# A change to a kernel

A Trainium2 kernel in raw Bass. Each change is traced through the code before it is run; then its result is given, and at the end why.

## The inputs

From the reference program:

~~~python
kernel_name = 'mk_seq_postln_d1_jaxref_r8_1ad984'
_drawn_inputs = setup_inputs
def setup_inputs(seed: int=0):
    np.random.seed(seed)
    _w = jnp.asarray
    def _L0_attn_setup():
        import jax, jax.numpy as jnp
        import numpy as np
        D_MODEL = 256
        N_HEADS = 32
        N_KV_HEADS = 8
        HEAD_DIM = D_MODEL // N_HEADS
        ROPE_BASE = 10000.0
        def _rope_cos_sin(seq_len, dtype):
            inv_freq = 1.0 / ROPE_BASE ** (jnp.arange(0, HEAD_DIM, 2, dtype=jnp.float32) / HEAD_DIM)
            t = jnp.arange(seq_len, dtype=jnp.float32)
            freqs = jnp.einsum('i,j->ij', t, inv_freq)
            emb = jnp.concatenate([freqs, freqs], axis=-1)
            return (jnp.cos(emb).astype(dtype), jnp.sin(emb).astype(dtype))
        def _rotate_half(x):
            x1, x2 = (x[..., :HEAD_DIM // 2], x[..., HEAD_DIM // 2:])
            return jnp.concatenate([-x2, x1], axis=-1)
        key = jax.random.key(seed)
        ks = jax.random.split(key, 5)
        B, S = (1, 256)
        x = jax.random.normal(ks[0], (B, S, D_MODEL), dtype=jnp.float32)
        sc = 1.0 / np.sqrt(D_MODEL)
        Wq = jax.random.normal(ks[1], (D_MODEL, D_MODEL), dtype=jnp.float32) * sc
        Wk = jax.random.normal(ks[2], (N_KV_HEADS * HEAD_DIM, D_MODEL), dtype=jnp.float32) * sc
        Wv = jax.random.normal(ks[3], (N_KV_HEADS * HEAD_DIM, D_MODEL), dtype=jnp.float32) * sc
        Wo = jax.random.normal(ks[4], (D_MODEL, D_MODEL), dtype=jnp.float32) * sc
        return {'x': x, 'Wq': Wq, 'Wk': Wk, 'Wv': Wv, 'Wo': Wo}
    _L0_attn_in = _L0_attn_setup()
    def _L0_ffn_setup():
        import jax, jax.numpy as jnp
        import numpy as np
        def _sparsify_2to4(h):
            B, S, I = h.shape
            g = h.reshape(B, S, I // 4, 4)
            a = jnp.abs(g)
            _, idx = jax.lax.top_k(a, 2)
            pos = jnp.arange(4)
            mask = (pos == idx[..., 0:1]) | (pos == idx[..., 1:2])
            return (g * mask.astype(g.dtype)).reshape(B, S, I)
        key = jax.random.key(seed)
        k1, k2, k3, k4 = jax.random.split(key, 4)
        B, S, H, I = (4, 256, 256, 1024)
        x = jax.random.normal(k1, (B, S, H), dtype=jnp.float32)
        w_gate = jax.random.normal(k2, (H, I), dtype=jnp.float32) / np.sqrt(H)
        w_up = jax.random.normal(k3, (H, I), dtype=jnp.float32) / np.sqrt(H)
        w_down = jax.random.normal(k4, (I, H), dtype=jnp.float32) / np.sqrt(I)
        return {'x': x, 'w_gate': w_gate, 'w_up': w_up, 'w_down': w_down}
    _L0_ffn_in = _L0_ffn_setup()
    _d = {'L0_attn_x': _L0_attn_in['x'], 'L0_attn_Wq': _L0_attn_in['Wq'], 'L0_attn_Wk': _L0_attn_in['Wk'], 'L0_attn_Wv': _L0_attn_in['Wv'], 'L0_attn_Wo': _L0_attn_in['Wo'], 'L0_ffn_w_gate': _L0_ffn_in['w_gate'], 'L0_ffn_w_up': _L0_ffn_in['w_up'], 'L0_ffn_w_down': _L0_ffn_in['w_down']}
    _x0 = _d['L0_attn_x']
    _d['L0_attn_x'] = jax.random.normal(jax.random.fold_in(jax.random.key(seed), 1), (8, 512, 256), dtype=_x0.dtype)
    del _x0
    return _d
def setup_inputs(seed=0):
    import zlib
    import numpy as np
    out = dict(_drawn_inputs(seed))
    spreads = {}
    factors = {}
    for name, (base, spread) in spreads.items():
        noise = np.random.default_rng([zlib.crc32(name.encode()), seed]).standard_normal(out[name].shape)
        drawn = base * np.exp(spread * noise) if base else spread * noise
        out[name] = jnp.asarray(drawn.astype(out[name].dtype))
    for name, factor in factors.items():
        out[name] = (out[name] * factor).astype(out[name].dtype)
    return out
~~~

## The kernel

This version passes the check below. Parts that the changes do not touch are left out, as marked.

~~~python
from contextlib import ExitStack
import numpy as np
import concourse.bass as bass
from concourse import mybir
F32 = mybir.dt.float32
BF16 = mybir.dt.bfloat16
ALU = mybir.AluOpType
ACT = mybir.ActivationFunctionType
AX = mybir.AxisListType
P = 128
B, S, D = 8, 512, 256
H, KV, HD = 32, 8, 8
I = 1024
TT = S // P
KC = D // P
QK = (H + KV) * HD
QKV = QK + KV * HD
GROUPS = H // 4
SLOTS = H
PARTS = 3
AUG = 96
# ... lines 22 to 24 left out
HALF = S // 2
WINDOW = (19, 3)
WO_AT, GU_AT, DN_AT = 0, 5, 17
# ... lines 28 to 37 left out
PT_ORDER = [(0, 0), (1, 0), (2, 0), (0, 2), (1, 2), (2, 2), (0, 1), (1, 1), (2, 1)]
LAG = {"A": 1, "M": 1, "B": 0, "F": -1}
ROPE_CHUNKS = ((0, P), (P, P), (2 * P, 32), (2 * P + 32, 32))
# ... lines 41 to 46 left out
class Batch:
    def __init__(self, first, r=None, stride=2):
        self.first, self.r, self.stride = first, r, stride
    def plus(self, n):
        return Batch(self.first + n, self.r, self.stride)
    @property
    def real(self):
        return self.r is not None or 0 <= self.first < B
    @property
    def parity(self):
        return self.first % 2
    def count(self, per, more):
        v = self.first * per + more
        return max(v, 0) if self.r is None else v + self.r * (self.stride * per)
    @property
    def index(self):
        return self.count(1, 0)
def mb_count(step, name):
    n = 0
    for stage in "AMBF":
        per = sum(1 for _, _, s in MB_USES if s == stage)
        b = step.plus(LAG[stage])
        n = n + (b.count(per, 0) if step.r is not None else per * min(max(b.first, 0), B))
    here = 0
    for _, use, stage in MB_USES:
        if step.plus(LAG[stage]).real:
            here += 1
        if use == name:
            return n + here
    raise KeyError(name)
class Unit:
    def __init__(self, batch, half):
        self.batch, self.half = batch, half
    @property
    def real(self):
        return self.batch.real
    def count(self, per, more):
        return self.batch.count(2 * per, per * self.half + more)
def units(step, slot):
    last, this = step.plus(-1), step
    for unit, at in ((Unit(last, 0), slot + SLOTS - WINDOW[0]), (Unit(last, 1), slot - WINDOW[1]),
                     (Unit(this, 0), slot - WINDOW[0])):
        if unit.real:
            yield unit, at
def ma_bank(name):
    return {"wo": 1, "dn": 0}[name] if name in ("wo", "dn") else (int(name[2:]) + 1) % 2
def ma_count(unit, name):
    at = {"wo": 0, "dn": 11}[name] if name in ("wo", "dn") else 2 + int(name[2:])
    v = unit.count(10, at)
    return v if unit.batch.r is not None else min(max(v, 1), 20 * B)
def ma_free(unit, name):
    v = ma_count(unit, name) - 2
    return v if unit.batch.r is not None else max(v, 0)
def steps(eng):
# ... lines 101 to 107 left out
def layer_kernel(nc, x, xT, wqkv, wo, wg, wu, wd, ident, cos, sin, out):
    nc.disable_value_cache = True
    with ExitStack() as ctx:
        def sb(name, shape, dt=F32):
            return ctx.enter_context(nc.sbuf_tensor(name, shape, dt))
        def ps(name, shape, dt=F32):
            return ctx.enter_context(nc.psum_tensor(name, shape, dt))
        def sem(name):
            return ctx.enter_context(nc.semaphore(name))
        wqkv_sb = sb("wqkv_sb", [P, KC, QKV])
# ... lines 118 to 120 left out
        wd_sb = sb("wd_sb", [P, 8, D])
        id_f = sb("id_f", [P, P])
        id_b = sb("id_b", [P, P], BF16)
        cos_sb = sb("cos_sb", [P, TT, HD])
        sin_sb = sb("sin_sb", [P, TT, HD])
        half_neg = sb("half_neg", [P, 2])
# ... lines 127 to 133 stand in the diff
        k_stack = [sb(f"k_stack{n}", [P, KV, S], BF16) for n in range(2)]
        v_aug = [sb(f"v_aug{n}", [P, TT, KV, 32]) for n in range(2)]
        row_max = sb("row_max", [P, 2, 2, H // 2])
        max_rest = sb("max_rest", [P, 2, H // 2])
        neg_part = sb("neg_part", [P, 2, PARTS, H // 2], BF16)
        neg_T = sb("neg_T", [PARTS * H // 2, 2, HALF], BF16)
# ... lines 140 to 143 left out
        feat_T = sb("feat_T", [P, KC, HALF])
# ... lines 145 to 149 left out
        gate = sb("gate", [P, 2, 256])
        hid = sb("hid", [P, 8, HALF])
        mag = sb("mag", [P, 4, 256])
        beats = sb("beats", [P, 6, 256], BF16)
        wins = sb("wins", [P, 4, 256], BF16)
        ps_m = ps("ps_m", [P, 2, 512])
        ps_s = ps("ps_s", [P, 2, 512])
        ps_o = ps("ps_o", [P, 512])
# ... lines 158 to 174 stand in the diff
        aug_in = [sem("aug_in0"), sem("aug_in1")]
        st_ready = sem("st_ready")
        exp_done = sem("exp_done")
        pv_done = sem("pv_done")
        oT_copied = sem("oT_copied")
        recip_made = sem("recip_made")
        summed = [sem("summed1"), sem("summed2")]
        stat_made = [sem("stat_made1"), sem("stat_made2")]
        var_made = [sem("var_made1"), sem("var_made2")]
        rstd_made = [sem("rstd_made1"), sem("rstd_made2")]
        ln_done = [sem("ln_done1"), sem("ln_done2")]
        tanh_done = sem("tanh_done")
        gate_made = sem("gate_made")
        mag_made = sem("mag_made")
        compared = sem("compared")
        wins_made = sem("wins_made")
        sparse_made = sem("sparse_made")
        rot_step = sem("rot_step")
        neg_step = sem("neg_step")
        wins_step = sem("wins_step")
        v_zeroed = sem("v_zeroed")
# ... lines 196 to 201 stand in the diff
            sp.dma_start(xT_sb[:], xT[0]).then_inc(xT_in, 16)
            for dst, src in ((id_f, ident), (cos_sb, cos), (sin_sb, sin)):
# ... lines 204 to 220 stand in the diff
                if store:
                    sp.wait_ge(ln_done[1], unit.count(2, 2))
                    sp.dma_start(dram, xr[:, sl, :]).then_inc(out_done, 16)
                else:
                    sp.wait_ge(out_done, unit.count(16, -16))
                    sp.dma_start(xr[:, sl, :], dram).then_inc(x_in, 16)
            def move_maxima(step, b, q):
                sp.wait_ge(mb_read, mb_count(step, f"mt{q}"))
                hf, hh = q // 2, q % 2
                sp.dma_start(q_stack[b.parity][AUG:AUG + 3, 16 * hh:16 * hh + 16, HALF * hf:HALF * hf + HALF],
                             neg_T[:, q % 2, :]).then_inc(aug_in[q % 2], 16)
            for step in steps(sp):
                bA, bM, bB, bF = (step.plus(LAG[s]) for s in "AMBF")
                if bF.real:
                    move_x(Unit(bF, 1), False)
                if bA.plus(1).real:
                    sp.wait_ge(mb_filled, mb_count(step, "qkv3"))
                    sp.dma_start(xT_sb[:], xT[bA.plus(1).index]).then_inc(xT_in, 16)
                if bB.real:
# ... lines 240 to 258 stand in the diff
                    move_x(Unit(bF, 1), True)
                if bM.real:
                    move_maxima(step, bM, 0)
            sp.wait_ge(out_done, 32 * B)
        @block.tensor
        def _(pe):
            pe.wait_ge(early_in, 16 * 4)
# ... lines 266 to 274 stand in the diff
            def key_scores(step, slot, i):
                b = step.plus(LAG["B"])
                g, pair, kt, hf = key_tile(slot, i)
                n = 4 * slot + i
                head = 4 * g + 2 * pair
# ... lines 280 to 287 stand in the diff
                if quad == 0:
                    pe.wait_ge(v_built, b.count(1, 1))
                if quad % 4 == 0:
                    pe.wait_ge(oT_copied, b.count(8, quad // 4))
                pe.wait_ge(exp_done, b.count(128, 4 * quad + 4))
                for i in range(4):
                    g, pair, kt, hf = key_tile(quad, i)
                    mm = nc.tensor.matmul(ps_o[32 * i:32 * i + 32, :], v_aug[b.parity][:, kt, g, :],
# ... lines 296 to 302 stand in the diff
                    for t in range(2):
                        for h in range(2):
                            mm = nc.tensor.transpose(mb[:, (2 * t + h) * P:(2 * t + h + 1) * P],
                                                     oT_sb[:, (2 * h + t) * P:(2 * h + t + 1) * P], id_f[:])
                elif name.startswith("oT"):
                    half = int(name[2:])
                    pe.wait_ge(mb_read, mb_count(step, "ott7" if half else "ott3"))
                    for kc in range(KC):
                        for t in range(2):
                            mm = nc.tensor.transpose(mb[:, (2 * kc + t) * P:(2 * kc + t + 1) * P],
                                                     o_sb[:, t, kc * P:(kc + 1) * P], id_f[:])
                elif name.startswith("xT"):
                    half = int(name[2:])
                    pe.wait_ge(ln_done[0], Unit(b, half).count(2, 2))
                    for kc in range(KC):
                        for t in range(2):
                            mm = nc.tensor.transpose(mb[:, (2 * kc + t) * P:(2 * kc + t + 1) * P],
                                                     xr[:, 2 * half + t, kc * P:(kc + 1) * P], id_f[:])
                elif name.startswith("qkv"):
# ... lines 322 to 333 stand in the diff
                        for tt in range(TT):
                            mm = nc.tensor.transpose(mb_b[0:w, k * S + tt * P:k * S + (tt + 1) * P],
                                                     part[:, i, tt, c * P:c * P + w], id_b[:])
                else:
                    q = int(name[2:])
                    pe.wait_ge(neg_made, b.count(4, q + 1))
                    pe.sem_inc(passed, 1)
                    for qt in range(2):
                        mm = nc.tensor.transpose(mb_b[0:PARTS * H // 2, qt * P:(qt + 1) * P],
                                                 neg_part[:, qt, :, :].rearrange("p a h -> p (a h)"), id_b[:])
                mm.then_inc(mb_filled, 1)
            def project(step, unit, i):
                t, kc = i // 2, i % 2
                if i == 0:
                    pe.wait_ge(weights_in, 16 * 4)
                    pe.wait_ge(ma_read, ma_free(unit, "wo"))
                    pe.wait_ge(mb_read, mb_count(step, f"oT{unit.half}"))
                mm = nc.tensor.matmul(ma[:, ma_bank("wo"), t * D:(t + 1) * D], feat_T[:, kc, t * P:(t + 1) * P],
                                      wo_sb[:, kc, :], start=(kc == 0), stop=(kc == KC - 1))
                if i == 3:
                    mm.then_inc(ma_filled, 1)
            def gate_up(step, unit, f, i):
                kc = i % 2
                if i == 0:
                    pe.wait_ge(ma_read, ma_free(unit, f"gu{f}"))
                if f == 0 and i == 0:
                    pe.wait_ge(mb_read, mb_count(step, f"xT{unit.half}"))
                mm = nc.tensor.matmul(ma[:, ma_bank(f"gu{f}"), (i // 2) * HALF:(i // 2 + 1) * HALF],
                                      (wg_sb, wu_sb)[i // 2][:, kc, f, :],
                                      feat_T[:, kc, :], start=(kc == 0), stop=(kc == KC - 1))
                if i == 3:
                    mm.then_inc(ma_filled, 1)
            def down(unit, k):
# ... lines 367 to 373 stand in the diff
                    mm.then_inc(ma_filled, 1)
            for step in steps(pe):
                bM, bB = step.plus(LAG["M"]), step.plus(LAG["B"])
                for slot in range(SLOTS):
                    for i in range(4):
                        if bB.real:
# ... lines 380 to 395 left out
                    if bB.real and slot >= 1:
                        values(step, slot - 1)
                if bB.real:
                    values(step, SLOTS - 1)
# ... lines 400 to 407 stand in the diff
                if i == 0:
                    act.wait_ge(pv_done, b.count(32, slot - 1))
                act.wait_ge(st_ready, b.count(128, n + 1))
                nc.scalar.activation(prob[:, n % 8, :], ps_s[:, n % 2, :], ACT.Exp, scale=SCALE).then_inc(exp_done, 1)
            def output_copy(b, g, last_use):
                act.wait_ge(pv_done, b.count(32, 4 * g + 4))
                if last_use is not None:
                    act.wait_ge(mb_filled, last_use)
                nc.scalar.copy(oT_sb[:], ps_o[:]).then_inc(oT_copied, 1)
            def side(step, slot, i):
                for at, name, stage in MB_USES:
                    b = step.plus(LAG[stage])
                    if at != (slot, i) or not b.real or name.startswith("ott"):
                        continue
                    act.wait_ge(mb_filled, mb_count(step, name))
                    if name.startswith("qkv"):
                        tt = int(name[3:])
# ... lines 425 to 437 stand in the diff
                            cp = nc.scalar.copy(part_T[0:w, 2 * u:2 * u + len(chunks), :],
                                                mb_b[0:w, 0:len(chunks) * S].rearrange("p (k t) -> p k t", t=S))
                            cp.then_inc(mb_read, 1)
                        else:
                            nc.scalar.copy(part_T[0:P, 2 * u, :], mb_b[0:P, 0:S])
                            nc.scalar.copy(part_T[0:KV * HD, 2 * u + 1, :], mb_b[0:KV * HD, S:2 * S]).then_inc(mb_read, 1)
                    elif name.startswith("mt"):
# ... lines 445 to 447 left out
                        nc.scalar.copy(neg_T[:, q % 2, :], mb_b[0:n, 0:HALF]).then_inc(mb_read, 1)
                    else:
                        unit = Unit(b, int(name[2:]))
                        if name.startswith("xT"):
                            act.wait_ge(ma_filled, ma_count(unit, "wo"))
                        else:
                            act.wait_ge(ma_filled, ma_count(unit, "gu0") - 3 if unit.batch.r is not None else
                                        max(ma_count(unit, "gu0") - 3, 0))
                        nc.scalar.copy(feat_T[:].rearrange("p k t -> p (k t)"), mb[:, :]).then_inc(mb_read, 1)
            for step in steps(act):
                bB, bF = step.plus(LAG["B"]), step.plus(LAG["F"])
                for slot in range(SLOTS):
                    if slot == 1 and bF.real:
                        output_copy(bF, 7, mb_count(step.plus(-1), "ott6"))
                    if slot % 4 == 1 and slot >= 5 and bB.real:
                        g = slot // 4 - 1
                        prev = f"ott{g - 1}" if g else "ott7"
                        output_copy(bB, g, mb_count(step, prev) if g or bF.real else None)
                    for i in range(4):
                        if bB.real:
                            exps(step, slot, i)
                        for unit, at in units(step, slot):
                            if i == 0 and GU_AT < at <= GU_AT + 8:
                                f = at - GU_AT - 1
                                act.wait_ge(ma_filled, ma_count(unit, f"gu{f}"))
                                nc.scalar.activation(gate[:, f % 2, :], ma[:, ma_bank(f"gu{f}"), 0:HALF], ACT.Tanh,
                                                     scale=0.5).then_inc(tanh_done, 1)
                            if i == 3 and at in MAG_AT:
                                t = MAG_AT.index(at)
                                act.wait_ge(ma_read, ma_count(unit, f"gu{4 * t + 3}"))
# ... lines 478 to 491 stand in the diff
                head, qt = max_tile(n)
                q = n // 32
                if n % 32 == 0:
                    dve.wait_ge(neg_made, b.count(4, q - 1))
# ... lines 496 to 498 left out
            def normalise_group(step, b, name):
                g = int(name[3:])
                dve.wait_ge(mb_filled, mb_count(step, name))
                t = mb[:, :].rearrange("p (t i c) -> p t i c", t=2, i=8)
                nc.vector.reciprocal(recip[:], t[:, :, :, HD]).then_inc(recip_made, 1)
                dve.wait_ge(recip_made, b.count(8, g + 1))
                o = o_sb[:, :, 64 * (g % 4):64 * (g % 4) + 64].rearrange("p t (i d) -> p t i d", i=8)
                nc.vector.tensor_tensor(o, t[:, :, :, 0:HD], recip[:].unsqueeze(3).broadcast_to([P, 2, 8, HD]),
                                        ALU.mult).then_inc(mb_read, 1)
            def residual(unit, norm, name):
                dve.wait_ge(ma_filled, ma_count(unit, name))
                first = 2 * unit.half
                sl = xr[:, first:first + 2, :]
                nc.vector.tensor_tensor(sl, ma[:, ma_bank(name), :].rearrange("p (k d) -> p k d", k=2), sl,
                                        ALU.add).then_inc(ma_read, 1)
                dve.wait_ge(ma_read, ma_count(unit, name))
                for k in range(2):
                    nc.vector.bn_stats(stats[:, first + k, :], xr[:, first + k, :]).then_inc(summed[norm], 1)
                    dve.wait_ge(summed[norm], unit.count(2, k + 1))
                    dve.sem_inc(passed, 1)
                    nc.vector.bn_aggr(mv[:, first + k, :], stats[:, first + k, :]).then_inc(stat_made[norm], 1)
            def normalise(unit, norm):
                dve.wait_ge(rstd_made[norm], unit.count(1, 1))
                for tt in (2 * unit.half, 2 * unit.half + 1):
                    nc.vector.tensor_scalar(xr[:, tt, :], xr[:, tt, :], mv[:, tt, 0:1], rstd[:, tt:tt + 1],
                                            ALU.subtract, ALU.mult).then_inc(ln_done[norm], 1)
            def swiglu(unit, f):
                dve.wait_ge(tanh_done, unit.count(8, f + 1))
                g, bank = gate[:, f % 2, :], ma_bank(f"gu{f}")
                nc.vector.scalar_tensor_tensor(out=g, in0=g, scalar=1.0, in1=ma[:, bank, 0:HALF],
                                               op0=ALU.add, op1=ALU.mult).then_inc(gate_made, 1)
                dve.wait_ge(gate_made, unit.count(8, f + 1))
                nc.vector.scalar_tensor_tensor(out=hid[:, f, :], in0=g, scalar=0.5, in1=ma[:, bank, HALF:2 * HALF],
                                               op0=ALU.mult, op1=ALU.mult).then_inc(ma_read, 1)
            def compare(unit, t):
                dve.wait_ge(mag_made, unit.count(2, t + 1))
                dve.wait_ge(wins_made, unit.count(2, t))
# ... lines 536 to 539 left out
            def sparsify(unit, t):
                dve.wait_ge(wins_made, unit.count(2, t + 1))
                for j, (op, bound) in enumerate(((ALU.is_ge, 2.0), (ALU.is_ge, 1.0), (ALU.is_ge, 0.0), (ALU.is_le, 1.0))):
                    h = hid[:, 4 * t + j, :]
                    last = nc.vector.scalar_tensor_tensor(out=h, in0=wins[:, j, :], scalar=bound, in1=h,
                                                          op0=op, op1=ALU.mult)
# ... lines 546 to 551 stand in the diff
                            row_maximum(bB, 4 * (slot + LEAD) + i)
                        if slot >= H - LEAD and bM.real:
                            row_maximum(bM, 4 * (slot + LEAD - H) + i)
                        for at, name, stage in MB_USES:
                            b = step.plus(LAG[stage])
                            if at == (slot, i) and b.real and name.startswith("ott"):
                                if name == "ott0" and bF.real:
                                    dve.wait_ge(mb_filled, mb_count(step, "oT1"))
                                if name == "ott4":
                                    dve.wait_ge(mb_filled, mb_count(step, "oT0"))
                                normalise_group(step, b, name)
                        for unit, at in units(step, slot):
# ... lines 564 to 568 left out
                            if i == 1 and GU_AT < at <= GU_AT + 8:
                                swiglu(unit, at - GU_AT - 1)
                            if i == 1 and at in COMPARE_AT:
                                compare(unit, COMPARE_AT.index(at))
                            if i == 3 and at in SPARSE_AT:
# ... lines 574 to 580 stand in the diff
            for n in range(2):
                nc.gpsimd.memset(v_aug[n][:], 0.0).then_inc(v_zeroed, 1)
            nc.gpsimd.memset(half_neg[:], -0.5)
            pool.wait_ge(v_zeroed, 2)
            nc.gpsimd.memset(v_aug[0][:, :, :, HD:HD + 1], 1.0)
            nc.gpsimd.memset(v_aug[1][:, :, :, HD:HD + 1], 1.0).then_inc(consts_set, 1)
            pool.wait_ge(early_in, 16 * 4)
            def build_v(step, b):
                pool.wait_ge(mb_read, mb_count(step, "qkv3"))
                pool.wait_ge(pv_done, b.plus(-2).count(32, 32))
                pool.sem_inc(passed, 1)
                nc.gpsimd.tensor_copy(v_aug[b.parity][:, :, :, 0:HD],
                                      v_raw[:].rearrange("p t (k d) -> p t k d", d=HD)).then_inc(v_built, 1)
            def split_negated(b, q, last_transposed):
                m = row_max[:, q % 2]
                if last_transposed is not None:
                    pool.wait_ge(mb_filled, last_transposed)
                pool.wait_ge(maxed, b.count(128, 32 * (q + 1)))
                pool.sem_inc(passed, 1)
                k = 4 * q
                nc.gpsimd.tensor_scalar(neg_part[:, :, 0, :], m, -1.0, None, ALU.mult).then_inc(neg_step, 1)
                pool.wait_ge(neg_step, b.count(16, k + 1))
                nc.gpsimd.tensor_tensor(max_rest[:], m, neg_part[:, :, 0, :], ALU.add).then_inc(neg_step, 1)
                pool.wait_ge(neg_step, b.count(16, k + 2))
                pool.sem_inc(passed, 1)
                nc.gpsimd.tensor_scalar(neg_part[:, :, 1, :], max_rest[:], -1.0, None, ALU.mult).then_inc(neg_step, 1)
                pool.wait_ge(neg_step, b.count(16, k + 3))
                nc.gpsimd.tensor_tensor(max_rest[:], max_rest[:], neg_part[:, :, 1, :], ALU.add).then_inc(neg_step, 1)
                pool.wait_ge(neg_step, b.count(16, k + 4))
                pool.sem_inc(passed, 1)
                nc.gpsimd.tensor_scalar(neg_part[:, :, 2, :], max_rest[:], -1.0, None, ALU.mult).then_inc(neg_made, 1)
            def inverse_std(unit, norm):
                pool.wait_ge(stat_made[norm], unit.count(2, 2))
                pool.sem_inc(passed, 1)
                sl = slice(2 * unit.half, 2 * unit.half + 2)
# ... lines 616 to 658 stand in the diff
                m01, m23, m02, m13, m03, m12 = (beats[:, k, :] for k in range(6))
                nc.gpsimd.tensor_tensor(wins[:, 0, :], m02, m03, ALU.add)
                nc.gpsimd.tensor_tensor(wins[:, 1, :], m13, m12, ALU.add)
                nc.gpsimd.tensor_tensor(wins[:, 2, :], m02, m12, ALU.add)
                nc.gpsimd.tensor_tensor(wins[:, 3, :], m03, m13, ALU.add).then_inc(wins_step, 1)
# ... lines 664 to 667 left out
                nc.gpsimd.tensor_tensor(wins[:, 3, :], wins[:, 3, :], m23, ALU.add).then_inc(wins_made, 1)
            for step in steps(pool):
                bA, bM, bB = (step.plus(LAG[s]) for s in "AMB")
                for slot in range(SLOTS):
                    for unit, at in units(step, slot):
# ... lines 673 to 676 left out
                        if at == DN_AT + 4:
                            inverse_std(unit, 1)
                    if slot == 4 and bB.real:
                        split_negated(bB, 1, mb_count(step.plus(-1), "mt0"))
                    if slot in (12, 20) and bB.real:
# ... lines 682 to 692 stand in the diff
    x = np.asarray(L0_attn_x)
    wq = np.asarray(L0_attn_Wq).reshape(2, H // 2, HD, D).transpose(0, 2, 1, 3).reshape(H * HD, D)
    wk = np.asarray(L0_attn_Wk).reshape(2, KV // 2, HD, D).transpose(0, 2, 1, 3).reshape(KV * HD, D)
    wqkv = np.concatenate([wq, wk, np.asarray(L0_attn_Wv)], axis=0)
    def chunks(w):
# ... lines 698 to 724 left out
~~~

## The check

Each version is built for the chip and then run in the instruction-level simulator with its race detector on. The run must end, and the outputs must be finite and agree with the reference within bounds. A version can fail by a data race, a semaphore race, a deadlock, NaN or inf, wrong values, a read of memory that it has not written, or a refusal by the build. The simulator fills memory that was never written with NaN and refuses most reads of bytes that still belong to an earlier tile.

## Change 1, to the kernel above

~~~diff
--- before.py
+++ after.py
@@ -127,7 +127,7 @@
         xT_sb = sb("xT_sb", [P, KC, S])
         qk_sb = sb("qk_sb", [P, TT, QK])
         v_raw = sb("v_raw", [P, TT, KV * HD])
-        rot_s = sb("rot_s", [P, TT, P])
+        rot_s = [sb(f"rot_s{n}", [P, TT, w]) for n, w in enumerate((P, 32))]
         part = sb("part", [P, PARTS, TT, QK], BF16)
         part_T = sb("part_T", [P, len(PT_ORDER), S], BF16)
         q_stack = [sb(f"q_stack{n}", [P, H, S], BF16) for n in range(2)]
@@ -158,17 +158,23 @@
         ma = ps("ma", [P, 2, 512])
         mb = ps("mb", [P, 512])
         mb_b = mb[:, :].bitcast(BF16)
+        def qkv_bank(b, tt):
+            return (mb, ps_o, ps_s[:, 0, :], ps_s[:, 1, :])[tt] if b.r is None and b.first == 0 else mb
         early_in = sem("early_in")
         weights_in = sem("weights_in")
         consts_set = sem("consts_set")
-        k_zeroed = sem("k_zeroed")
+        stack_set = [sem("stack_set0"), sem("stack_set1")]
+        zeroed = sem("zeroed")
         xT_in = sem("xT_in")
         x_in = sem("x_in")
         ma_filled, ma_read = sem("ma_filled"), sem("ma_read")
         mb_filled, mb_read = sem("mb_filled"), sem("mb_read")
         v_built = sem("v_built")
         parts_made = sem("parts_made")
-        stack_lo, stack_hi = sem("stack_lo"), sem("stack_hi")
+        first_q = sem("first_q")
+        first_q_step = sem("first_q_step")
+        first_k_step = sem("first_k_step")
+        stack_in = [sem("stack_in0"), sem("stack_in1")]
         scored = sem("scored")
         maxed = sem("maxed")
         neg_made = sem("neg_made")
@@ -196,6 +202,32 @@
         passed = sem("passed")
         out_done = sem("out_done")
         block = ctx.enter_context(nc.Block())
+        def rotate(eng, ops, chunk, done, n):
+            off, w = ROPE_CHUNKS[chunk]
+            q = qk_sb[:, :, off:off + w].rearrange("p t (d h) -> p t d h", d=HD)
+            heads = w // HD
+            s = rot_s[chunk // 2][:, :, 0:w].rearrange("p t (d h) -> p t d h", d=HD)
+            c_ = cos_sb[:].unsqueeze(3).broadcast_to([P, TT, HD, heads])
+            s_ = sin_sb[:].unsqueeze(3).broadcast_to([P, TT, HD, heads])
+            eng.wait_ge(done, n)
+            ops.tensor_tensor(s[:, :, 0:4], q[:, :, 4:8], s_[:, :, 0:4], ALU.mult)
+            ops.tensor_tensor(s[:, :, 4:8], q[:, :, 0:4], s_[:, :, 4:8], ALU.mult).then_inc(done, 1)
+            eng.wait_ge(done, n + 1)
+            ops.tensor_tensor(q, q, c_, ALU.mult).then_inc(done, 1)
+            eng.wait_ge(done, n + 2)
+            ops.tensor_tensor(q, q, s, ALU.add).then_inc(done, 1)
+        def split(eng, ops, cols, done, n, made):
+            q = qk_sb[:, :, cols]
+            for i in range(PARTS):
+                eng.wait_ge(done, n + 2 * i)
+                eng.sem_inc(passed, 1)
+                cast = ops.tensor_copy(part[:, i, :, cols], q)
+                if i == PARTS - 1:
+                    cast.then_inc(made, 1)
+                    break
+                cast.then_inc(done, 1)
+                eng.wait_ge(done, n + 2 * i + 1)
+                ops.tensor_tensor(q, q, part[:, i, :, cols], ALU.subtract).then_inc(done, 1)
         @block.sync
         def _(sp):
             sp.dma_start(wqkv_sb[:], wqkv).then_inc(early_in, 16)
@@ -204,17 +236,16 @@
                 sp.dma_start(dst[:], src).then_inc(early_in, 16)
             for dst, src in ((wo_sb, wo), (wg_sb, wg), (wu_sb, wu), (wd_sb, wd)):
                 sp.dma_start(dst[:], src).then_inc(weights_in, 16)
-            def scatter(b, chunk, half, done):
-                par = b.parity
+            def send_q(b, half, i):
+                for j in range(PARTS):
+                    row = 24 * i + 8 * j
+                    sp.dma_start(q_stack[b.parity][row:row + 8, 16 * half:16 * half + 16, :],
+                                 part_T[:, PT_ORDER.index((i, half)), :]).then_inc(stack_in[half], 16)
+            def send_k(b, half, j):
                 for i in range(PARTS):
-                    for j in range(PARTS):
-                        row = 24 * i + 8 * j
-                        src = part_T[:, PT_ORDER.index((i, chunk)), :]
-                        sp.dma_start(q_stack[par][row:row + 8, 16 * half:16 * half + 16, :],
-                                     src).then_inc(done, 16)
-                        src = part_T[32 * half:32 * half + 32, PT_ORDER.index((j, 2)), :]
-                        sp.dma_start(k_stack[par][row:row + 8, 4 * half:4 * half + 4, :],
-                                     src).then_inc(done, 16)
+                    row = 24 * i + 8 * j
+                    sp.dma_start(k_stack[b.parity][row:row + 8, 4 * half:4 * half + 4, :],
+                                 part_T[32 * half:32 * half + 32, PT_ORDER.index((j, 2)), :]).then_inc(stack_in[half], 16)
             def move_x(unit, store):
                 sl = slice(2 * unit.half, 2 * unit.half + 2)
                 dram = (out if store else x)[unit.batch.index].rearrange("(t p) d -> p t d", p=P)[:, sl, :]
@@ -240,19 +271,32 @@
                     move_maxima(step, bB, 1)
                 if bF.real:
                     move_x(Unit(bF, 0), True)
+                if bA.real:
+                    if bA.first < 2 and bA.r is None:
+                        sp.wait_ge(stack_set[bA.first], 1 + bA.first)
+                    sp.wait_ge(pv_done, bA.plus(-2).count(32, 32))
+                    sp.wait_ge(mb_read, mb_count(step, "pT0"))
+                    send_q(bA, 0, 0)
+                    send_q(bA, 0, 1)
+                    sp.wait_ge(mb_read, mb_count(step, "pT1"))
+                    send_q(bA, 0, 2)
+                    send_k(bA, 0, 0)
+                    sp.wait_ge(mb_read, mb_count(step, "pT2"))
+                    send_k(bA, 0, 1)
+                    send_k(bA, 0, 2)
                 if bB.real:
                     move_maxima(step, bB, 2)
                 if bA.real:
-                    if bA.first < 2 and bA.r is None:
-                        sp.wait_ge(consts_set, 3)
-                    sp.wait_ge(pv_done, bA.plus(-2).count(32, 32))
-                    sp.wait_ge(mb_read, mb_count(step, "pT2"))
-                    scatter(bA, 0, 0, stack_lo)
+                    for j in range(PARTS):
+                        send_k(bA, 1, j)
                 if bB.real:
                     move_x(Unit(bB, 0), False)
                 if bA.real:
+                    sp.wait_ge(mb_read, mb_count(step, "pT3"))
+                    send_q(bA, 1, 0)
+                    send_q(bA, 1, 1)
                     sp.wait_ge(mb_read, mb_count(step, "pT4"))
-                    scatter(bA, 1, 1, stack_hi)
+                    send_q(bA, 1, 2)
                 if bB.real:
                     move_maxima(step, bB, 3)
                 if bF.real:
@@ -266,9 +310,9 @@
             def max_scores(b, n):
                 head, qt = max_tile(n)
                 if n == 0:
-                    pe.wait_ge(stack_lo, b.count(288, 288))
+                    pe.wait_ge(stack_in[0], b.count(288, 288))
                 if n == 32:
-                    pe.wait_ge(stack_hi, b.count(288, 288))
+                    pe.wait_ge(stack_in[1], b.count(288, 288))
                 pe.wait_ge(maxed, b.count(128, n - 1))
                 nc.tensor.matmul(ps_m[:, n % 2, :], q_stack[b.parity][0:AUG, head, qt * P:(qt + 1) * P],
                                  k_stack[b.parity][0:AUG, head // 4, :], start=True, stop=True).then_inc(scored, 1)
@@ -280,8 +324,8 @@
                 if slot % 8 == 0 and i == 0:
                     pe.wait_ge(aug_in[slot // 8 % 2], b.count(32, 16 * (slot // 16 + 1)))
                 pe.wait_ge(exp_done, b.count(128, n - 1))
-                nc.tensor.matmul(ps_s[:, n % 2, :], k_stack[b.parity][:, g, kt * P:(kt + 1) * P],
-                                 q_stack[b.parity][:, head:head + 2, HALF * hf:HALF * hf + HALF],
+                nc.tensor.matmul(ps_s[:, n % 2, :], k_stack[b.parity][0:AUG + 3, g, kt * P:(kt + 1) * P],
+                                 q_stack[b.parity][0:AUG + 3, head:head + 2, HALF * hf:HALF * hf + HALF],
                                  start=True, stop=True).then_inc(st_ready, 1)
             def values(step, quad):
                 b = step.plus(LAG["B"])
@@ -296,7 +340,10 @@
                                           prob[:, (4 * quad + i) % 8, :], start=(kt == 0), stop=(kt == 3))
                 mm.then_inc(pv_done, 1)
             def side_mb(step, name, b):
-                pe.wait_ge(mb_read, mb_count(step, name) - 1)
+                if name.startswith("qkv") and b.r is None and b.first == 0:
+                    pass
+                else:
+                    pe.wait_ge(mb_read, mb_count(step, name) - 1)
                 if name.startswith("ott"):
                     g = int(name[3:])
                     pe.wait_ge(oT_copied, b.count(8, g + 1))
@@ -322,12 +369,15 @@
                     tt = int(name[3:])
                     pe.wait_ge(xT_in, b.count(16, 16))
                     for kc in range(KC):
-                        mm = nc.tensor.matmul(mb[:, 0:QKV], xT_sb[:, kc, tt * P:(tt + 1) * P], wqkv_sb[:, kc, :],
+                        mm = nc.tensor.matmul(qkv_bank(b, tt)[:, 0:QKV], xT_sb[:, kc, tt * P:(tt + 1) * P], wqkv_sb[:, kc, :],
                                               start=(kc == 0), stop=(kc == KC - 1))
                 elif name.startswith("pT"):
                     u = int(name[2:])
-                    pe.wait_ge(consts_set, 3)
-                    pe.wait_ge(parts_made, b.count(1, 1))
+                    pe.wait_ge(consts_set, 2)
+                    if not (b.r is None and b.first == 0) or u > 0:
+                        pe.wait_ge(parts_made, b.count(1, 1))
+                    if b.r is None and b.first == 0:
+                        pe.wait_ge(first_q, 1 if u < 3 else 2)
                     pe.sem_inc(passed, 1)
                     for k, (i, c) in enumerate(PT_ORDER[2 * u:2 * u + 2]):
                         w = P if c < 2 else KV * HD
@@ -367,7 +417,8 @@
                 t, n = k // 8, k % 8
                 if k == 0:
                     pe.wait_ge(ma_read, ma_free(unit, "dn"))
-                    pe.wait_ge(sparse_made, unit.count(2, 2))
+                if k in (0, 4):
+                    pe.wait_ge(sparse_made, unit.count(2, k // 4 + 1))
                 mm = nc.tensor.matmul(ma[:, ma_bank("dn"), t * D:(t + 1) * D], hid[:, n, t * P:(t + 1) * P],
                                       wd_sb[:, n, :], start=(n == 0), stop=(n == 7))
                 if k == 15:
@@ -400,8 +451,6 @@
         @block.scalar
         def _(act):
             act.wait_ge(early_in, 16 * 4)
-            nc.scalar.mul(q_stack[1][:].bitcast(F32).rearrange("p h t -> p (h t)"),
-                          id_f[:, 0:1].broadcast_to([P, H * S // 2]), 0.0).then_inc(consts_set, 1)
             def exps(step, slot, i):
                 b = step.plus(LAG["B"])
                 n = 4 * slot + i
@@ -425,13 +474,13 @@
                         if tt == 0:
                             act.wait_ge(parts_made, b.count(1, 0))
                             act.wait_ge(v_built, b.count(1, 0))
-                        nc.scalar.copy(v_raw[:, tt, :], mb[:, QK:QKV])
-                        nc.scalar.copy(qk_sb[:, tt, :], mb[:, 0:QK]).then_inc(mb_read, 1)
+                        nc.scalar.copy(v_raw[:, tt, :], qkv_bank(b, tt)[:, QK:QKV])
+                        nc.scalar.copy(qk_sb[:, tt, :], qkv_bank(b, tt)[:, 0:QK]).then_inc(mb_read, 1)
                     elif name.startswith("pT"):
                         u = int(name[2:])
                         if u == 0:
-                            act.wait_ge(stack_lo, b.count(288, 0))
-                            act.wait_ge(stack_hi, b.count(288, 0))
+                            act.wait_ge(stack_in[0], b.count(288, 0))
+                            act.wait_ge(stack_in[1], b.count(288, 0))
                         chunks = PT_ORDER[2 * u:2 * u + 2]
                         if len({c < 2 for _, c in chunks}) == 1:
                             w = P if chunks[0][1] < 2 else KV * HD
@@ -478,14 +527,15 @@
                                 act.wait_ge(compared, unit.count(2, t))
                                 nc.scalar.activation(mag[:], hid[:, 4 * t:4 * t + 4, :], ACT.Abs).then_inc(mag_made, 1)
                         side(step, slot, i)
+                    if step.r is None and step.first == -1 and slot == 16:
+                        nc.scalar.mul(q_stack[1][:].bitcast(F32).rearrange("p h t -> p (h t)"),
+                                      id_f[:, 0:1].broadcast_to([P, H * S // 2]), 0.0).then_inc(stack_set[1], 1)
         @block.vector
         def _(dve):
-            for n in range(2):
-                nc.vector.memset(k_stack[n][:].bitcast(F32), 0.0).then_inc(k_zeroed, 1)
-            dve.wait_ge(k_zeroed, 2)
-            for n in range(2):
-                nc.vector.memset(k_stack[n][AUG:AUG + 3, :, :], 1.0)
+            nc.vector.memset(k_stack[0][:].bitcast(F32), 0.0).then_inc(zeroed, 1)
             nc.vector.memset(q_stack[0][:].bitcast(F32), 0.0)
+            dve.wait_ge(zeroed, 1)
+            nc.vector.memset(k_stack[0][AUG:AUG + 3, :, :], 1.0).then_inc(stack_set[0], 1)
             dve.wait_ge(early_in, 16 * 4)
             nc.vector.tensor_copy(id_b[:], id_f[:]).then_inc(consts_set, 1)
             def row_maximum(b, n):
@@ -546,6 +596,14 @@
                 last.then_inc(sparse_made, 1)
             for step in steps(dve):
                 bM, bB, bF = (step.plus(LAG[s]) for s in "MBF")
+                if step.r is None and step.first == -1:
+                    dve.wait_ge(mb_read, mb_count(step, "qkv3"))
+                    for half in range(2):
+                        rotate(dve, nc.vector, half, first_q_step, 7 * half)
+                        split(dve, nc.vector, slice(P * half, P * half + P), first_q_step, 7 * half + 3, first_q)
+                    nc.vector.memset(k_stack[1][:].bitcast(F32), 0.0).then_inc(zeroed, 1)
+                    dve.wait_ge(zeroed, 2)
+                    nc.vector.memset(k_stack[1][AUG:AUG + 3, :, :], 1.0).then_inc(stack_set[1], 1)
                 for slot in range(SLOTS):
                     for i in range(4):
                         if slot < H - LEAD and bB.real:
@@ -574,7 +632,7 @@
                                 sparsify(unit, SPARSE_AT.index(at))
                             if i == 1 and at == DN_AT + 4:
                                 residual(unit, 1, "dn")
-                            if i == 1 and at == DN_AT + 5:
+                            if i == 1 and at == DN_AT + 7:
                                 normalise(unit, 1)
         @block.gpsimd
         def _(pool):
@@ -616,43 +674,6 @@
                 nc.gpsimd.tensor_scalar(var_eps[:, sl], mv[:, sl, 1], EPS, None, ALU.add).then_inc(var_made[norm], 1)
                 pool.wait_ge(var_made[norm], unit.count(1, 1))
                 nc.gpsimd.tensor_tensor(rstd[:, sl], var_eps[:, sl], half_neg[:], ALU.pow).then_inc(rstd_made[norm], 1)
-            def rotate(step, b, k):
-                if k == 0:
-                    pool.wait_ge(mb_read, mb_count(step, "qkv3"))
-                off, w = ROPE_CHUNKS[k]
-                q = qk_sb[:, :, off:off + w].rearrange("p t (d h) -> p t d h", d=HD)
-                heads = w // HD
-                s = rot_s[:, :, 0:w].rearrange("p t (d h) -> p t d h", d=HD)
-                c_ = cos_sb[:].unsqueeze(3).broadcast_to([P, TT, HD, heads])
-                s_ = sin_sb[:].unsqueeze(3).broadcast_to([P, TT, HD, heads])
-                n = 3 * k
-                if n > 0:
-                    pool.wait_ge(rot_step, b.count(16, n))
-                nc.gpsimd.tensor_tensor(s[:, :, 0:4], q[:, :, 4:8], s_[:, :, 0:4], ALU.mult)
-                nc.gpsimd.tensor_tensor(s[:, :, 4:8], q[:, :, 0:4], s_[:, :, 4:8], ALU.mult).then_inc(rot_step, 1)
-                pool.wait_ge(rot_step, b.count(16, n + 1))
-                nc.gpsimd.tensor_tensor(q, q, c_, ALU.mult).then_inc(rot_step, 1)
-                pool.wait_ge(rot_step, b.count(16, n + 2))
-                nc.gpsimd.tensor_tensor(q, q, s, ALU.add).then_inc(rot_step, 1)
-            def split(step, b):
-                if not (b.r is None and b.first == 0):
-                    pool.wait_ge(mb_filled, mb_count(step.plus(-1), "pT4"))
-                n = 12
-                pool.wait_ge(rot_step, b.count(16, n))
-                pool.sem_inc(passed, 1)
-                for i in range(PARTS):
-                    cast = nc.gpsimd.tensor_copy(part[:, i], qk_sb[:])
-                    if i == PARTS - 1:
-                        cast.then_inc(parts_made, 1)
-                        break
-                    cast.then_inc(rot_step, 1)
-                    n += 1
-                    pool.wait_ge(rot_step, b.count(16, n))
-                    nc.gpsimd.tensor_tensor(qk_sb[:], qk_sb[:], part[:, i], ALU.subtract).then_inc(rot_step, 1)
-                    n += 1
-                    pool.wait_ge(rot_step, b.count(16, n))
-                    pool.sem_inc(passed, 1)
-                assert n == 16
             def count_wins(unit, t):
                 pool.wait_ge(compared, unit.count(2, t + 1))
                 pool.wait_ge(sparse_made, unit.count(2, t))
@@ -682,11 +703,22 @@
                         split_negated(bB, slot // 8 + 1, mb_count(step, f"mt{slot // 8}"))
                     if slot == 28 and bM.real:
                         split_negated(bM, 0, mb_count(step, "mt3") if bB.real else None)
-                    if bA.real and 3 <= slot < 3 + len(ROPE_CHUNKS):
-                        rotate(step, bA, slot - 3)
-                    if bA.real and slot == 7:
-                        split(step, bA)
-                        build_v(step, bA)
+                    if bA.real and slot == 3:
+                        pool.wait_ge(mb_read, mb_count(step, "qkv3"))
+                    if bA.real and bA.r is None and bA.first == 0:
+                        if slot == 3:
+                            rotate(pool, nc.gpsimd, 2, first_k_step, 0)
+                            rotate(pool, nc.gpsimd, 3, first_k_step, 3)
+                            split(pool, nc.gpsimd, slice(2 * P, QK), first_k_step, 6, parts_made)
+                            build_v(step, bA)
+                    elif bA.real:
+                        n = bA.plus(-1).count(16, 0)
+                        if 3 <= slot < 3 + len(ROPE_CHUNKS):
+                            rotate(pool, nc.gpsimd, slot - 3, rot_step, n + 3 * (slot - 3))
+                        if slot == 7:
+                            pool.wait_ge(mb_filled, mb_count(step.plus(-1), "pT4"))
+                            split(pool, nc.gpsimd, slice(0, QK), rot_step, n + 12, parts_made)
+                            build_v(step, bA)
 def kernel(L0_attn_x, L0_attn_Wq, L0_attn_Wk, L0_attn_Wv, L0_attn_Wo, L0_ffn_w_gate, L0_ffn_w_up, L0_ffn_w_down):
     import concourse.bacc as _bacc
     from concourse.bass_utils import run_bass_kernel_spmd as _run
~~~

### Trace

**Step 1, the hunks in order.**
- `rot_s` becomes two tensors, widths 128 and 32.
- `qkv_bank` sends batch 0's four QKV products to `mb`, `ps_o`, `ps_s[0]`, `ps_s[1]`.
- Semaphores `stack_set`, `zeroed`, `first_q`, `first_q_step`, `first_k_step`, `stack_in` replace `k_zeroed`, `stack_lo`, `stack_hi`.
- `rotate` and `split` become generic over the engine.
- `scatter` becomes `send_q` and `send_k`, with a new SP order.
- `max_scores` waits on `stack_in`; `key_scores` reads partitions 0:99.
- `side_mb` skips a wait for batch 0's qkv; `pT` waits differ.
- `down` waits on `sparse_made` twice.
- ACT's zeroing of `q_stack[1]` moves to step -1, slot 16.
- DVE's `k_stack[1]` fill moves into step -1, after batch 0's query work.
- `normalise(unit, 1)` moves from `DN_AT + 5` to `DN_AT + 7`.
- Pool does only the key columns for batch 0.

**Step 2, space.** `rot_s[1]` adds 4·32·4 = 512 bytes per partition. The total cannot be formed because some tensors are left out. PSUM gains no tensor: 2+2+1+2+1 = 8 banks.

**Step 3, qkv banks.** QKV = 320+64 = 384 columns, inside one 512-column bank. Can PE write over unread data once the `mb_read` wait is gone? tt = 0..3 use four distinct banks, each written once. ACT still waits `mb_filled` for each name, and PE fills in program order. `pT0` takes the ordinary branch and waits `mb_read` for all four reads before it writes `mb`. PE's `ps_s` and `ps_o` writes at step 0 come later on PE than that wait, so ACT's reads are finished. The Trainium skill's PSUM page forbids two engines in the same bank and quadrant at once; here ACT reads one bank while PE fills another.

**Step 4, DVE chain, batch 0.** DVE waits `mb_read` at `qkv3`. Half 0: rotate with n=0 gives `first_q_step` 1, 2, 3. Split with n=3: wait 3, cast to 4, wait 4, subtract to 5, wait 5, cast to 6, wait 6, subtract to 7, wait 7, final cast raises `first_q` to 1. Half 1 starts at n=7: 8, 9, 10, then split from 10 up to 14, and `first_q` = 2. Each dependent pair has a wait; the skill's VectorE page says that the DRAIN does not make a same-engine read-after-write safe.

**Step 5, Pool chain, batch 0.** Chunks 2 and 3 raise `first_k_step` from 0 to 6. Split with n=6 ends at a wait for 10 and raises `parts_made` to 1. Does it meet DVE in memory? Columns 256:320 against 0:256 of `qk_sb` and `part`, and `rot_s[1]` against `rot_s[0]`, are disjoint. Width 32 fits `rot_s[1]`, and `cos_sb` and `sin_sb` are only read.

**Step 6, pT waits.** u=0 transposes (0,0) and (1,0), query half 0, needing `first_q` ≥ 1. u=1 has (2,0) and (0,2); u=2 has (1,2) and (2,2); both also wait `parts_made` ≥ 1. u=3 and 4 hold half 1 and wait `first_q` ≥ 2. `consts_set` has two increments left, DVE's `id_b` and Pool's `v_aug`, so 2 is their full sum.

**Step 7, reuse at batch 1.** ACT's qkv0 overwrites `qk_sb` after `parts_made` ≥ 1 and `v_built` ≥ 1. Is DVE finished? ACT earlier took `mb_filled` for batch 0's `pT3`, and PE issued that after `first_q` ≥ 2. DVE's final cast is therefore ordered. Pool's batch 1 write to `rot_s[0]` follows `mb_read` at qkv3, behind the same chain. `part` is rewritten after `mb_filled` at `pT4`.

**Step 8, later counts.** Batch 1: n = `bA.plus(-1).count(16, 0)` = 0; chunks wait 0, 3, 6, 9; split starts at 12 and ends at 16. Batch 2 starts at 16, batch 7 at 96. Each batch contributes 12+4 increments and batch 0 none. The counts agree.

**Step 9, stack DMAs.** Per half: `send_q` 3·3 and `send_k` 3·3, 18 transfers, 288. `send_q(b, h, i)` fills rows 24i+8j from part i; `send_k(b, h, j)` fills rows 24i+8j from part j, the old product pairing. Half 0's keys need (0,2) from `pT1`, then (1,2) and (2,2) from `pT2`, each waited. Half 1 takes (0,1) and (1,1) after `pT3`, (2,1) after `pT4`. `part_T` is rewritten after both full counts.

**Step 10, initial contents.** `stack_set[0]` rises at DVE's last stack-0 memset, queued behind the `q_stack[0]` memset. `stack_set[1]` needs 2, one from ACT and one from DVE, and SP waits `1 + bA.first` = 2 for batch 1. DVE waits `zeroed` ≥ 2 before the ones. Rows 72:96 are zero on both parities. Rows 96:99 of `q_stack` come from `move_maxima`, and for `k_stack` they are ones. Dropping rows 99:128 removes zero products only; the contraction of 99 starts at partition 0.

**Step 11, down.** k=0..3 read hid 0..3, covered by sparsify t=0 and count 1; k=4 waits for count 2 before hid 4; k=8..15 follow. Bank 0 is still guarded by `ma_free(unit, "dn")`.

**Step 12, normalise.** at=24 falls on slot 11 for (last,0) and slot 27 for (last,1), both below 32. Pool's `inverse_std` at 21 precedes it, and `rstd_made` is waited. Stores wait `ln_done[1]`, so SP sees the later result. The next load of that half waits `out_done`.

**Step 13, SP order.** SP now waits `pT0`, `pT1`, `pT2` before `move_maxima(bB, 2)`. PE blocks at slot 16, i=0 on `aug_in[0]`, which that move raises. Is `pT2` filled before slot 16? If not, SP and PE wait on each other. The slots are in `MB_USES`, whose lines are left out. Printed bounds: Pool splits at slot 7, and the old SP order had `pT4` before `move_maxima(bB, 3)`, required by slot 24. Five uses must therefore fit between about slot 7 and 24, which allows `pT2` before 16 without proving it. The store ahead needs DVE slot 11, still before 16. `pv_done` for `bA - 2` comes from quad 31 of the previous step, already issued on PE. This one stays open.

**Step 14, step -1 liveness.** DVE blocks on `mb_read` for `qkv3`, which needs PE, ACT and the input DMAs only. ACT's slot 16 multiply needs `id_f`, already waited. No cycle appears.

**Step 15, weighing.** Counts, banks and first writes close. The riskiest new access is ACT's batch 1 overwrite of `qk_sb` after DVE's query work, closed by `pe.wait_ge(first_q, 1 if u < 3 else 2)` through `mb_filled`. The remaining exposure is a hang if the unseen `pT2` slot is 16 or later. The forecast is a pass, with deadlock as the main alternative.

Verdict before the run: it passes the check (chance of passing: 76 in 100).

### Result

The version failed with a data race.

~~~text
PsumBankConflict: PSUM bank conflict (core 0): PE WRITE(ma) and the earlier Activation READ(ma) both use PSUM bank 5, partitions 0-31, and nothing orders them: the earlier instruction is Activation instruction #1424 and engine PE is only synchronized with Activation instructions through #1423.
Prior Instruction I-16519 : ACT Activation wait:S[ma_filled]>=159 out=[dt.float32@gate_set+256:[[512, 128], [1, 256]]] in=[dt.float32@ma_set:[[1024, 128], [1, 256]], 0, 0.5, 0] func=ActivationFunctionType.Tanh  update:S[tanh_done]++1
Current Instruction I-11224 :  PE Matmult wait:S[sparse_made]>=31 out=[dt.float32@ma_set:[[1024, 128], [1, 256]]] in=[dt.float32@wd_sb_set:[[2048, 128], [1, 256]], dt.float32@hid_set:[[2048, 128], [1, 128]]] start_tensor_calc=True stop_tensor_calc=False tile_size=(128, 128) tile_position=(0, 0) 
~~~

## Trying a fix

The message sets PE's first `down` matmul, a write of `ma` bank 0 (PSUM bank 5) waiting `sparse_made` >= 31, against the earlier Activation Tanh #1424, which waits `ma_filled` >= 159 and reads the same bank. 159 = 10*15 + 2 + 7 is `gu7` of unit 15; 31 = 2*15 + 1 is the new half wait.

`ma_free(unit, "dn")` is `ma_count` - 2. For unit 15 `ma_count` clamps 161 to 160, because no further `wo` follows, so PE waits only `ma_read` >= 158, the read of `gu6`. The old wait for both `sparse_made` counts hid this; `pe.wait_ge(sparse_made, unit.count(2, k // 4 + 1))` exposes it.

A repair can wait for the `gu7` read. `swiglu` raises that count after `tanh_done`, so it covers ACT too. Naming it in `down` keeps the split wait. The low clamp leaves unit 0's `gu0` one short, but its `xT` wait already follows the `wo` read.

~~~diff
--- before.py
+++ after.py
@@ -417,5 +417,5 @@
                 t, n = k // 8, k % 8
                 if k == 0:
-                    pe.wait_ge(ma_read, ma_free(unit, "dn"))
+                    pe.wait_ge(ma_read, ma_count(unit, "gu7"))
                 if k in (0, 4):
                     pe.wait_ge(sparse_made, unit.count(2, k // 4 + 1))
~~~

The wait becomes 10u + 9 for every unit, equal to the old value except at unit 15, where 158 becomes 159. DVE reaches 159 only after `tanh_done` >= 128 and after both `swiglu` reads of bank 0, so the Tanh and the DVE reads are ordered before the matmul. No deadlock is added, since the original wait for the second sparsify was stronger. What remains is a second fault hidden late in the run or in left-out lines, which seems unlikely. Chance of passing: 88 in 100.

The patched version passed the check.

The pass confirms the one-line repair, though the patched version was not run on a chip. It cures the fault: the wait is 10u + 9 for all units, and only unit 15 changes, from 158 to 159. The split `sparse_made` wait and the rest of the change stay, and no legitimate overlap is given up. `ma_free` still returns 158 for unit 15's `dn`, but no printed line asks it for that now.

## Why change 1 failed

Before the change, the wait for the second sparsify protected the bank by a longer chain. ACT takes the second half's magnitudes only after `act.wait_ge(ma_read, ma_count(unit, f"gu{4 * t + 3}"))`, which for t=1 is gu7's read. Pool's win count and DVE's second sparsify come after that, so a PE that waited for it was behind both readers of the bank.

The deciding rule comes from the message and the Trainium skill's PSUM page: two engines that may be in one bank and quadrant at once must be ordered. On a chip an overlap raises an error and corrupts reads, and an early write could destroy gu7's values; how often is not run.

The trace in hindsight. Step 11 went wrong: "Bank 0 is still guarded by `ma_free(unit, "dn")`". No number was put in, though the change had just removed the stronger `sparse_made` wait from k=0. It was assumed that count minus 2 always names the previous user of the bank, which the clamp breaks for the last unit. Step 11 checked that `hid` was ready, not what else the old wait had been ordering.

Step 15 repeats the error with "Counts, banks and first writes close", and its riskiest access was the `qk_sb` overwrite rather than this bank. Step 13's hang over the `pT2` slot was left open; the patched version leaves the SP order as the change made it and ran to the end, so that hang does not occur.

To carry over. When a wait is weakened or split, list every access the old value ordered, PSUM bank reads included, and evaluate the remaining waits with numbers, the first and last units included, where a clamp in a count helper can shift them.
